# A change to a kernel

A Trainium2 kernel in raw Bass. Each change is traced through the code before it is run; then its result is given, and at the end why.

## The inputs

From the reference program:

~~~python
kernel_name = 'mk_adaln_d1_jaxref_r4_ba4b26'
_drawn_inputs = setup_inputs
def setup_inputs(seed: int=0):
    np.random.seed(seed)
    _w = jnp.asarray
    def _L0_attn_setup():
        import jax, jax.numpy as jnp
        import numpy as np
        NUM_HEADS = 16
        key = jax.random.key(seed)
        k1, k2, k3, k4 = jax.random.split(key, 4)
        B, N, D = (4, 512, 256)
        inputs = jax.random.normal(k1, (B, N, D), dtype=jnp.float32)
        w_in = jax.random.normal(k2, (3 * D, D), dtype=jnp.float32) * D ** (-0.5)
        w_out = jax.random.normal(k3, (D, D), dtype=jnp.float32) * D ** (-0.5)
        b_out = jax.random.normal(k4, (D,), dtype=jnp.float32) * 0.02
        return {'inputs': inputs, 'w_in': w_in, 'w_out': w_out, 'b_out': b_out}
    _L0_attn_in = _L0_attn_setup()
    def _L0_ffn_setup():
        import jax, jax.numpy as jnp
        import numpy as np
        DIM = 256
        def _reference_tuple_inner(x, W_r, W_k, W_v, mu_r, mu_k):
            B, T, C = x.shape
            x_prev = jnp.concatenate([jnp.zeros((B, 1, C), x.dtype), x[:, :-1, :]], axis=1)
            xr = mu_r * x + (1.0 - mu_r) * x_prev
            xk = mu_k * x + (1.0 - mu_k) * x_prev
            r = jax.nn.sigmoid(jnp.einsum('btc,dc->btd', xr, W_r))
            k = jnp.einsum('btc,dc->btd', xk, W_k)
            k_act = jnp.square(jax.nn.relu(k))
            out = r * jnp.einsum('btc,dc->btd', k_act, W_v)
            new_state = x[:, -1, :]
            return (out, new_state)
        key = jax.random.key(seed)
        ks = jax.random.split(key, 6)
        B, T, C = (8, 512, DIM)
        x = jax.random.normal(ks[0], (B, T, C), dtype=jnp.float32)
        s = 1.0 / np.sqrt(C)
        W_r = jax.random.uniform(ks[1], (C, C), jnp.float32, -s, s)
        W_k = jax.random.uniform(ks[2], (C, C), jnp.float32, -s, s)
        W_v = jax.random.uniform(ks[3], (C, C), jnp.float32, -s, s)
        mu_r = jax.random.uniform(ks[4], (C,), jnp.float32)
        mu_k = jax.random.uniform(ks[5], (C,), jnp.float32)
        return {'x': x, 'W_r': W_r, 'W_k': W_k, 'W_v': W_v, 'mu_r': mu_r, 'mu_k': mu_k}
    _L0_ffn_in = _L0_ffn_setup()
    _L0_c = _w((lambda *s: np.random.randn(*s).astype(np.float32) * 0.05)(8, 256))
    _L0_wmod = _w((lambda *s: np.random.randn(*s).astype(np.float32) * 0.05)(256, 6 * 256) * 256 ** (-0.5))
    _d = {'L0_attn_inputs': _L0_attn_in['inputs'], 'L0_attn_w_in': _L0_attn_in['w_in'], 'L0_attn_w_out': _L0_attn_in['w_out'], 'L0_attn_b_out': _L0_attn_in['b_out'], 'L0_ffn_W_r': _L0_ffn_in['W_r'], 'L0_ffn_W_k': _L0_ffn_in['W_k'], 'L0_ffn_W_v': _L0_ffn_in['W_v'], 'L0_ffn_mu_r': _L0_ffn_in['mu_r'], 'L0_ffn_mu_k': _L0_ffn_in['mu_k'], 'L0_c': _L0_c, 'L0_wmod': _L0_wmod}
    _x0 = _d['L0_attn_inputs']
    _d['L0_attn_inputs'] = jax.random.normal(jax.random.fold_in(jax.random.key(seed), 1), (8, 1024, 256), dtype=_x0.dtype)
    del _x0
    return _d
def setup_inputs(seed=0):
    import zlib
    import numpy as np
    out = dict(_drawn_inputs(seed))
    spreads = {}
    factors = {'L0_attn_b_out': 25.454,
     'L0_ffn_W_r': 8.0,
     'L0_ffn_W_k': 3.02,
     'L0_ffn_W_v': 2.769,
     'L0_ffn_mu_r': 8.0,
     'L0_ffn_mu_k': 5.006}
    for name, (base, spread) in spreads.items():
        noise = np.random.default_rng([zlib.crc32(name.encode()), seed]).standard_normal(out[name].shape)
        drawn = base * np.exp(spread * noise) if base else spread * noise
        out[name] = jnp.asarray(drawn.astype(out[name].dtype))
    for name, factor in factors.items():
        out[name] = (out[name] * factor).astype(out[name].dtype)
    return out
~~~

## The kernel

This version passes the check below. Parts that the changes do not touch are left out, as marked.

~~~python
from contextlib import ExitStack
import concourse.bass as bass
from concourse import mybir
F32 = mybir.dt.float32
F32R = mybir.dt.float32r
BF16 = mybir.dt.bfloat16
I32 = mybir.dt.int32
ALU = mybir.AluOpType
ACT = mybir.ActivationFunctionType
AX_X = mybir.AxisListType.X
P = 128
B, N, D, H = 8, 1024, 256, 16
HD = D // H
KC = D // P
NT = N // P
G = 4
HALF = 512
QT = 256
STEPS = 12
EPS = 1e-5
SCALE = float(HD) ** -0.5
MASKED = -3.0e38
Q_PARTS = (0, 0, 0, 1, 1, 2)
K_PARTS = (0, 1, 2, 0, 1, 0)
ROWS = len(Q_PARTS) * HD
MROWS = 3
# ... lines 27 to 32 stand in the diff
        spans = [(0, P * (i + 1))] if i < 4 else [(0, HALF), (HALF, P * (i + 1))]
        for second, (k0, k1) in enumerate(spans):
            width = k1 - k0
            heads = min(G, HALF // width)
            heads = 1 if heads == 3 else heads
            units += [(i, range(h, h + heads), k0, k1, second) for h in range(0, G, heads)]
# ... lines 39 to 49 stand in the diff
BACK_STEPS = dict(zip(BACK_UNITS, (2, 5, 9, 10, 13)))
BACK_END = 15
TAIL_LAG = 5
W_QK, W_V, W_O, W_R, W_K, W_F = 0, 1024, 1536, 2048, 2560, 3072
W_ALL = 3584
def build(nc, x, w_in_t, w_out_t, b_out, w_r_t, w_k_t, w_v_t, mu_r, mu_k, c_t, wmod, out):
    x_tiles = x.rearrange("b (t p) c -> b p t c", p=P)
    out_tiles = out.rearrange("b (t p) c -> b p t c", p=P)
    def wait(eng, sem, value):
        if not (isinstance(value, int) and value <= 0):
            eng.wait_ge(sem, value)
    with ExitStack() as ctx:
        def sb(name, shape, dt=F32):
            return ctx.enter_context(nc.sbuf_tensor(name, shape, dt))
        def ps(name, shape, dt=F32):
            return ctx.enter_context(nc.psum_tensor(name, shape, dt))
        def sem(name):
            return ctx.enter_context(nc.semaphore(name))
        passed = {name: sem(f"passed_{name}") for name in ("sp", "pool", "dve")}
        def wait_apart(eng, name, semaphore, value):
# ... lines 70 to 77 stand in the diff
        w_hi = sb("w_hi", [P, W_ALL], F32R)
        w_lo = sb("w_lo", [P, W_ALL], F32R)
# ... lines 80 to 85 left out
        mod_t = sb("mod_t", [P, B * 8])
# ... lines 87 to 90 left out
        q_stack = [sb(f"q_stack{i}", [ROWS + MROWS, G, N], BF16) for i in range(2)]
        k_stack = [sb(f"k_stack{i}", [ROWS + MROWS, G, N], BF16) for i in range(2)]
        q_parts = [sb(f"q_part{i}", [P, N], BF16) for i in range(3)]
        k_parts = [sb(f"k_part{i}", [P, N], BF16) for i in range(3)]
        qk_rest = sb("qk_rest", [P, HALF])
        v_ones = sb("v_ones", [P, NT, H, HD, 2])
        weights = sb("weights", [P, 2, G, HALF])
# ... lines 98 to 138 left out
        recip_rows = [nc.dram_tensor(f"recip_rows{i}", (H, HALF), F32, kind="Internal").ap() for i in range(2)]
# ... lines 140 to 147 left out
        mod_ready = sem("mod_ready")
        gates_done = sem("gates_done")
# ... lines 150 to 156 stand in the diff
        max_split = sem("max_split")
        max_placed = [sem(f"max_placed{i}") for i in range(2)]
        cols_ready = sem("cols_ready")
        exp_done = sem("exp_done")
# ... lines 161 to 181 left out
        parts_done = sem("parts_done")
# ... lines 183 to 209 left out
        wmod_sb = weights[:].rearrange("p a h n -> p (a h n)")[:, 0:KC * 6 * D].rearrange("p (k n) -> p k n", k=KC)
# ... lines 211 to 218 left out
        def attends(kind):
            return kind in ("start", "second", "mid", "last")
        def fronts(kind):
            return kind in ("first", "start", "second", "mid")
        def backs(kind):
            return kind in ("second", "mid", "last", "drain")
        def has_rows(kind, s):
            return fronts(kind) if s == G - 1 else attends(kind)
        def has_late(kind, s):
            return backs(kind) if s == 0 else attends(kind)
        def pipeline(eng, body):
# ... lines 230 to 235 left out
            body(B, "drain")
        def timeline(b, kind):
            if kind == "drain":
                for t in range((G - 1) * TAIL_LAG + BACK_END):
                    at = [(b - 1, G - 1, t + STEPS)] + [(b, s, t - TAIL_LAG * s) for s in range(G)]
                    yield 0, t, [(bb, s, u) for bb, s, u in at if 0 <= u < BACK_END]
                return
            for s in range(G):
                for t in range(STEPS):
                    at = []
                    if s > 0 and backs(kind):
                        at.append((b, s - 1, t + STEPS))
                    if s == 0 and kind in ("mid", "last"):
                        at.append((b - 1, G - 1, t + STEPS))
# ... lines 250 to 257 stand in the diff
            return b * (UNITS * G) + (UNITS * (s + 1) + u)
        def quarters(b, s):
            return b * G + (s - G)
        def front_unit(b, kind, s, t):
            if s == 0 and attends(kind):
# ... lines 263 to 275 left out
        def back_unit(bb, s, u):
            for name, step in BACK_STEPS.items():
                if u == step:
                    return name, quarters(bb, s) + 1
            return None
        def dense_units(b, kind):
            units = []
# ... lines 283 to 291 left out
        BEFORE = {"start": "first", "second": "start", "mid": "second", "last": "mid", "drain": "last"}
        def gaps(t):
            first, n = sum(PER_STEP[:t]), PER_STEP[t]
            out = [[] for _ in range(5)]
            for k in range(n):
                out[k * 5 // n].append(first + k)
            return out
# ... lines 299 to 302 left out
        def _(sp):
# ... lines 304 to 307 left out
            sp.dma_start(wmod_sb, wmod.rearrange("(k p) n -> p k n", p=P)).then_inc(small_loaded, 16)
            sp.dma_start(c_sb.rearrange("p (k b) -> p k b", k=KC),
                         c_t.rearrange("(k p) b -> p k b", p=P)).then_inc(small_loaded, 16)
            with nc.allow_non_contiguous_dma("two short columns"):
                sp.dma_start(mus[:, 0, :], mu_r.rearrange("(k p) -> p k", p=P)).then_inc(small_loaded, 16)
                sp.dma_start(mus[:, 1, :], mu_k.rearrange("(k p) -> p k", p=P)).then_inc(small_loaded, 16)
            sp.dma_start(b_rows, b_out.rearrange("(a n) -> a n", a=1).partition_broadcast(B)
                         .rearrange("q a n -> q (a n)")).then_inc(small_loaded, 16)
            sp.wait_ge(gates_done, 1)
            sp.dma_start(gate_rows, gate_out.rearrange("p a n -> p (a n)")).then_inc(gate_stored, 16)
            sp.wait_ge(gate_stored, 16)
# ... lines 319 to 333 stand in the diff
                sp.dma_start(att[64 * (s % 2):64 * (s % 2) + 64, s // 2, cols],
                             val_out[half][0:P:2, :]).then_inc(att_placed[half], 16)
                sp.dma_start(sums[half][32 * s:32 * s + 32, :],
                             val_out[half][1:P:32, :]).then_inc(att_placed[half], 16)
            def spread_recips(b, half):
                hold(recip_done, b * 2 + (half + 1))
                sp.dma_start(recip_rows[half].rearrange("h n -> (h n)").rearrange("(p n) -> p n", p=P),
                             sums[half][:]).then_inc(recip_stored[half], 16)
                hold(recip_stored[half], b * 16 + 16)
                hold(att_done, b * 2 + half)
                for c in range(KC):
                    rows = recip_rows[half][8 * c:8 * c + 1, :]
                    sp.dma_start(recips[:, c, :], bass.AP(tensor=rows.tensor, offset=rows.offset,
                                                          ap=[[HALF, 8], [0, HD], [1, HALF]])
                                 ).then_inc(recip_in[half], 16)
            def load_residual(b, s):
                if isinstance(b, int) and b == B:
                    hold(val_done, val_index(b, 0, 0) - 1)
                    sp.dma_start(xq_tail[s], x_tiles[b - 1, :, 2 * s:2 * s + 2, :]).then_inc(xq_tail_in[s], 16)
# ... lines 353 to 356 left out
            def load_gates(b):
                hold(x1_done, quarters(b, 0))
                sp.dma_start(gates_att[:].rearrange("p a n -> p (a n)"),
                             gate_rows[bass.ds(b - 1, 1), 0:2 * D].partition_broadcast(P)).then_inc(gates_att_in, 16)
            def load_mix_gate(b):
                hold(out_done, quarters(b, 0))
                sp.dma_start(gates_mix[:], gate_rows[bass.ds(b - 1, 1), 2 * D:3 * D].partition_broadcast(P)
                             ).then_inc(gates_mix_in, 16)
# ... lines 365 to 371 stand in the diff
                        for quarter in range(G) if kind == "drain" else [s]:
                            load_residual(b, quarter)
                    if has_late(kind, s):
                        if s == 1:
                            hold(att_done, b * 2)
                        if s == 0:
# ... lines 378 to 383 stand in the diff
                    if attends(kind):
                        hold(max_done, unit_index(b, s - 1, MT1) + 1)
# ... lines 386 to 391 stand in the diff
                    if attends(kind):
                        if s == 0:
                            hold(att_done, b * 2 - 1)
                        place_values(b, s, 0)
                    if has_rows(kind, s):
                        hold(max_done, unit_index(b, s, MT0) + 1)
# ... lines 398 to 403 stand in the diff
            for i in range(2):
                sp.wait_ge(out_stored[i], 16 * 2 * (B - 1))
            sp.wait_ge(out_stored_tail, 16 * G)
        @block.gpsimd
        def _(pool):
# ... lines 409 to 422 left out
            def rstd(var, mv, out_t, mv_done, var_done, rstd_done, count):
                wait_apart(pool, "pool", mv_done, count)
                nc.gpsimd.tensor_scalar(var[:], mv[:, :, 1], EPS, None, ALU.add).then_inc(var_done, 1)
# ... lines 426 to 432 stand in the diff
            def front(b, kind, s, t):
# ... lines 434 to 441 stand in the diff
                    nc.gpsimd.tensor_tensor(side[2][:, cols], qk_rest[:], side[1][:, cols],
                                            ALU.subtract).then_inc(parts_done, 1)
                if unit and unit[0] == "transposed":
                    _, k, count = unit
                    cols = slice(QT * k, QT * (k + 1))
                    pool.wait_ge(free["transposed"], count)
                    nc.gpsimd.tensor_tensor(h_lo[:, :, cols], h_full[:], h_hi[:, :, cols].bitcast(F32),
                                            ALU.subtract).then_inc(h_lo_done, 1)
                if s == 1 and fronts(kind) and t + 2 in T_STEPS:
                    k = T_STEPS.index(t + 2)
                    rstd(var_a, mv_a, rstd_a, mv_a_done, var_a_done, rstd_a_done, b * 4 + (4 + k + 1))
            def back(b, s, u):
# ... lines 454 to 470 left out
                if u == 6:
                    now, before = h2[s % 2], h2[1 - s % 2]
# ... lines 473 to 475 left out
                    else:
                        nc.gpsimd.tensor_copy(now[:, :, 0:1], before[:, :, QT:QT + 1]).then_inc(prev_col_done, 1)
# ... lines 478 to 481 left out
                if u == 8:
                    wait(pool, ready["key"], q)
# ... lines 484 to 502 left out
            def body(b, kind):
                for s, t, at in timeline(b, kind):
# ... lines 505 to 507 left out
                    for item in at:
                        back(*item)
            pipeline(nc.gpsimd, body)
        @block.scalar
        def _(act):
            act.wait_ge(w_loaded, 96)
            nc.scalar.activation(w_hi[:], w_raw, ACT.Copy).then_inc(w_hi_done, 1)
# ... lines 515 to 527 stand in the diff
                nc.scalar.activation(val_out[half][:], val_ps[:], ACT.Copy).then_inc(val_copied, 1)
            def front(b, kind, s, t):
                unit = front_unit(b, kind, s, t)
                if not unit:
                    return
                name, k, count = unit
                act.wait_ge(ready[name], count)
                if name == "v":
                    if k == 0:
                        wait(act, val_done, val_index(b, 0, 0))
                    nc.scalar.activation(v_ones[:, 2 * k:2 * k + 2, :, :, 0],
                                         dense_ps[:].rearrange("p a (h d) -> p a h d", h=H), ACT.Copy
                                         ).then_inc(free["v"], 1)
# ... lines 541 to 549 stand in the diff
                        act.wait_ge(mod_a_done, b + 2)
                    wait(act, h_lo_done, count - 1)
                    for c in range(KC):
                        nc.scalar.activation(h_full[:, c, :], dense_ps[:, c, :], ACT.Identity,
                                             bias=mod_front[:, c:c + 1], scale=mod_front[:, 2 + c:3 + c])
                    for c in range(KC):
                        last = nc.scalar.activation(h_hi[:, c, QT * k:QT * (k + 1)], dense_ps[:, c, :],
                                                    ACT.Identity, bias=mod_front[:, c:c + 1],
                                                    scale=mod_front[:, 2 + c:3 + c])
                    last.then_inc(free["transposed"], 1)
            def back(b, s, u):
                q = quarters(b, s)
                if u == 1:
                    act.wait_ge(att_done, b * 2 - (1 if s < 2 else 0))
                    wait(act, ready["out"], q)
                    nc.scalar.activation(o_hi[:], att_n[:, :, QT * s:QT * (s + 1)], ACT.Copy).then_inc(o_hi_done, 1)
                if u == 6:
                    act.wait_ge(ready["norm"], q + 1)
                    if s == 0:
                        act.wait_ge(mod_c_done, b)
                    for c in range(KC):
                        last = nc.scalar.activation(h2[s % 2][:, c, 1:1 + QT], dense_ps[:, c, :], ACT.Identity,
                                                    bias=mod_back[:, c:c + 1], scale=mod_back[:, 2 + c:3 + c])
                    last.then_inc(free["norm"], 1)
                if u == 8:
                    wait(act, ready["key"], q)
                    for m in range(2):
                        act.wait_ge(mixed_done, q * 2 + (m + 1))
                        nc.scalar.activation(mix_hi[:, m], mixed[:, m], ACT.Copy).then_inc(mix_hi_done, 1)
                if u == 10:
                    act.wait_ge(ready["recept"], q + 1)
                    wait(act, free["value"], q)
                    nc.scalar.activation(recept[:], dense_ps[:], ACT.Tanh, scale=0.5).then_inc(free["recept"], 1)
                if u == 11:
                    act.wait_ge(ready["key"], q + 1)
                    nc.scalar.activation(k_relu[:], dense_ps[:], ACT.Relu).then_inc(free["key"], 1)
                    act.wait_ge(free["key"], q + 1)
                    wait(act, ready["value"], q)
                    nc.scalar.activation(k_sq[:], k_relu[:], ACT.Square)
# ... lines 589 to 600 stand in the diff
                        copy_values(b, s, 0)
                    front(b, kind, s, t)
            pipeline(nc.scalar, body)
        @block.vector
        def _(dve):
            for i in range(2):
                nc.vector.memset(k_stack[i][ROWS:ROWS + MROWS, :, :], 1.0)
# ... lines 608 to 610 left out
            nc.vector.scalar_tensor_tensor(c_silu, c_tanh, 1.0, c_sb, ALU.add, ALU.mult).then_inc(setup_chain, 1)
            dve.wait_ge(setup_chain, 1)
# ... lines 613 to 619 stand in the diff
                last = nc.vector.tensor_scalar(mods[:, :, i:i + 2], mods[:, :, i:i + 2], 1.0, None, ALU.add)
            last.then_inc(setup_done, 1)
            gate_in = dense_flat[0:B, :]
# ... lines 623 to 639 left out
            dve.wait_ge(gate_stored, 16)
            nc.vector.memset(zero_col[:], 0.0).then_inc(setup_done, 1)
# ... lines 642 to 648 stand in the diff
                    wait(dve, max_placed[half], (b * G + (s + 1)) * 48)
                    nc.vector.tensor_copy(max_rows[half][:], bank[:].bitcast(BF16)[0:3 * G, 0:HALF]
                                          ).then_inc(max_done, 1)
# ... lines 652 to 654 left out
                nc.vector.reduce_max(dest, bank[:, 0:len(heads) * (k1 - k0)].rearrange(
                    "p (h k) -> p h k", h=len(heads)), AX_X).then_inc(max_done, 1)
                if u == FIRST_HALF - 1:
# ... lines 658 to 660 left out
            def split_max(b, s, half, upto):
                chain = b * (7 * G) + (7 * (s + 1) + 3 * half)
                dve.wait_ge(max_done, upto)
                src = max_a[:, 4 * half:4 * half + 4]
                parts = max_parts[half]
# ... lines 666 to 669 left out
                nc.vector.tensor_scalar(parts[:, :, 0:G], src, -1.0, None, ALU.mult).then_inc(max_chain, 1)
# ... lines 671 to 674 left out
                nc.vector.tensor_copy(parts[:, :, G:2 * G], max_rest[:]).then_inc(max_chain, 1)
# ... lines 676 to 692 left out
            def front(b, kind, s, t):
# ... lines 694 to 697 left out
                if t + 1 in T_STEPS:
                    k = T_STEPS.index(t + 1)
                    wait(dve, ready["transposed"], b * 4 + (4 + k))
# ... lines 701 to 707 left out
                                    b * 4 + (4 + k + 1))
            def rest_of_qk(b, kind, s, t):
# ... lines 710 to 720 stand in the diff
                nc.vector.reciprocal(sums[half][:], sums[half][:]).then_inc(recip_done, 1)
            def back(b, s, u):
                q = quarters(b, s)
                xr = residual(b, s)
                if u == 0 and s < 2:
                    dve.wait_ge(recip_in[s], b * 32)
                    wait(dve, o_lo_done, quarters(b, 0) - (2 if s == 0 else 0))
                    cols = slice(HALF * s, HALF * (s + 1))
                    nc.vector.tensor_tensor(att_n[:, :, cols], att[:, :, cols], recips[:], ALU.mult
                                            ).then_inc(att_done, 1)
                if u == 0 and s == 0:
                    nc.vector.tensor_copy(mod_back[:], mod_t[:, bass.ds(b * 8 - 4, 4)]).then_inc(mod_c_done, 1)
                if u == 3:
                    dve.wait_ge(ready["out"], q + 1)
                    ga = gates_att[:, 0:1, :].broadcast_to([P, 2, D])
                    nc.vector.tensor_tensor(gated[:], dense_ps[:], ga, ALU.mult).then_inc(free["out"], 1)
                    dve.wait_ge(free["out"], q + 1)
                    dve.wait_ge(xb_done, q + 1)
                    nc.vector.tensor_tensor(xr, xr, gated[:], ALU.add).then_inc(x1_done, 1)
                if u == 4:
                    dve.wait_ge(x1_done, q + 1)
                    layernorm_stats(xr, stats_c, mv_c, stats_c_done, mv_c_done, q + 1)
                if u == 5:
                    wait(dve, ready["norm"], q)
                    layernorm_apply(xr, mv_c, rstd_c, xn_c, rstd_c_done, xn_c_done, q + 1)
                if u == 7:
                    dve.wait_ge(diff_done, q + 1)
                    wait(dve, mix_lo_done, q * 2)
                    for m in range(2):
                        for c in range(KC):
                            last = nc.vector.scalar_tensor_tensor(
                                mixed[:, m, c, :], h2_diff[:, c, :], mus[:, m, c:c + 1],
                                h2[s % 2][:, c, 0:QT], ALU.mult, ALU.add)
                        last.then_inc(mixed_done, 1)
                if u == 14:
                    dve.wait_ge(ready["value"], q + 1)
                    wait(dve, out_done, q)
                    nc.vector.scalar_tensor_tensor(mix_out[:], recept[:], 1.0, dense_ps[:], ALU.add, ALU.mult
                                                   ).then_inc(free["value"], 1)
            def body(b, kind):
                for s, t, at in timeline(b, kind):
                    units = gaps(t) if has_rows(kind, s) else [[]] * 5
                    if t == 1 and attends(kind):
                        maximum(b, s - 1, MT1)
                    for u in units[0]:
                        maximum(b, s, u)
                    for item in at:
                        back(*item)
                    front(b, kind, s, t)
                    for u in units[1] + units[2] + units[3]:
                        maximum(b, s, u)
                    rest_of_qk(b, kind, s, t)
                    for u in units[4]:
                        maximum(b, s, u)
                    if t == 8 and s == G - 1 and attends(kind):
# ... lines 776 to 780 left out
        def _(pe):
            pe.wait_ge(silu_done, 1)
# ... lines 783 to 789 stand in the diff
                    last = nc.tensor.matmul(dense_ps[0:B, i, :], silu[:, c, :], wmod_sb[:, c, col:col + D],
                                            start=(c == 0), stop=(c == KC - 1))
# ... lines 792 to 813 stand in the diff
                    for i in range(4):
                        last = nc.tensor.transpose(bank[:].bitcast(BF16)[0:3 * G, P * i:P * (i + 1)],
                                                   max_parts[half][:, i, :], ident_bf[:])
                    last.then_inc(rows_ready, 1)
                    return
                i, heads, k0, k1, _ = ORDER[u]
                width = k1 - k0
                stack = (s + 1) % 2
                diagonal = k1 == P * (i + 1)
                for n, h in enumerate(heads):
                    end = n == len(heads) - 1
                    last = nc.tensor.matmul(bank[:, n * width:(n + 1) * width],
                                            q_stack[stack][0:ROWS, h, P * i:P * (i + 1)],
                                            k_stack[stack][0:ROWS, h, k0:k1],
                                            start=(n == 0), stop=(end and not diagonal), skip_group_check=True)
                    if diagonal:
                        last = nc.tensor.matmul(bank[:, (n + 1) * width - P:(n + 1) * width], ident_bf[:],
                                                causal[:], start=False, stop=end, skip_group_check=True)
                last.then_inc(rows_ready, 1)
            def values(b, s, t):
                q0, q1, j = COL_STEPS[t]
                base = 0 if t < 4 else HALF
# ... lines 836 to 842 stand in the diff
                    pe.wait_ge(free["v"], b * 4 + {0: 1, 2: 2, 8: 4}[t])
                for h in range(G):
                    last = nc.tensor.matmul(val_ps[32 * h:32 * h + 32, q0 - base:q1 - base],
                                            v_ones[:, j, G * s + h].rearrange("p d a -> p (d a)"),
                                            weights[:, t % 2, h, 0:q1 - q0],
                                            start=(j == 0), stop=(q0 == P * j and q1 == q0 + P),
                                            skip_group_check=True)
                last.then_inc(val_done, 1)
# ... lines 851 to 855 left out
                return last
# ... lines 857 to 863 stand in the diff
                               lambda c: h_hi[:, c, cols], lambda c: h_lo[:, c, cols])
# ... lines 865 to 870 left out
            def tokens_times(a_hi, a_lo, at):
                for i in range(2):
                    cols = slice(P * i, P * (i + 1))
# ... lines 874 to 876 left out
            def front(unit):
                name, k, count = unit
                if name == "v":
                    for i in range(2):
                        cols = slice(P * (2 * k + i), P * (2 * k + i + 1))
# ... lines 882 to 891 left out
            def back(b, s, u):
                unit = back_unit(b, s, u)
                if not unit:
                    return
                name, count = unit
                if name == "out":
                    pe.wait_ge(o_lo_done, count)
                    last = tokens_times(o_hi[:], o_lo[:], W_O)
                if name == "norm":
                    pe.wait_ge(xn_c_done, count)
                    last = transposes(xn_c)
                if name == "recept":
                    pe.wait_ge(mix_lo_done, count * 2 - 1)
                    last = tokens_times(mix_hi[:, 0], mix_lo[:, 0], W_R)
                if name == "key":
                    pe.wait_ge(mix_lo_done, count * 2)
                    for m in range(KC):
                        last = product(dense_ps[:, m, :], w(w_hi, W_K, D, P * m, P * (m + 1)),
                                       w(w_lo, W_K, D, P * m, P * (m + 1)),
                                       lambda c: mix_hi[:, 1, c, :], lambda c: mix_lo[:, 1, c, :])
                if name == "value":
                    pe.wait_ge(k_lo_done, count)
                    last = tokens_times(k_hi[:], k_lo[:], W_F)
                last.then_inc(ready[name], 1)
            def body(b, kind):
                dense = dense_units(b, kind)
                before = [None] if kind == "first" else [dense_units(b - 1, BEFORE[kind])[-1]]
                def claim_dense():
                    if before[0]:
# ... lines 921 to 955 stand in the diff
    import concourse.bacc as bacc
    from concourse.bass_utils import run_bass_kernel_spmd
    w_in = np.asarray(inputs["L0_attn_w_in"])
    by_head = w_in[:2 * D].reshape(2, H // G, G, HD, D).transpose(0, 1, 3, 2, 4).reshape(2 * D, D)
# ... lines 960 to 978 left out
~~~

## The check

Each version is built for the chip and then run in the instruction-level simulator with its race detector on. The run must end, and the outputs must be finite and agree with the reference within bounds. A version can fail by a data race, a semaphore race, a deadlock, NaN or inf, wrong values, a read of memory that it has not written, or a refusal by the build. The simulator fills memory that was never written with NaN and refuses most reads of bytes that still belong to an earlier tile. The race detector takes semaphore waits and drains, with what follows from them, as order. Queue order serves between TensorE's matmuls and transposes, except in the row-tile case below; on another engine it does not order a compute instruction's write after an earlier compute instruction's read, whatever the distance. It also counts as data races, when nothing orders them, two engines on one PSUM bank and 32-partition quadrant, reads included; two matmuls from different row tiles of one tiling mode into one bank and quadrant; and two Pool instructions in which different Q7 cores both read or both write the same 16 partitions, the cores being counted from each operand's start partition. A wait on an engine's compute instruction covers its earlier compute instructions. Most reads of SBUF or PSUM bytes last written under another tensor's name are refused, padding included.

## Change 1, to the kernel above

~~~diff
--- before.py
+++ after.py
@@ -27,6 +27,10 @@
 FILL = 2 * len(Q_PARTS) * 16
 COL_STEPS = [(P * j, HALF, j) for j in range(4)] + [(max(HALF, P * j), N, j) for j in range(NT)]
 DIAGONAL = [t for t, (q0, _, j) in enumerate(COL_STEPS) if q0 == P * j]
+COL_HEADS = [{1: 4, 2: 2, 3: 1, 4: 1}[(q1 - q0) // P] for q0, q1, _ in COL_STEPS]
+COL_FIRST = [sum(G // n for n in COL_HEADS[:t]) for t in range(STEPS + 1)]
+COLS = COL_FIRST[STEPS]
+MT0_AFTER = 3
 def row_units():
     units = []
     for i in range(NT):
@@ -39,11 +43,11 @@
     return units
 ROW_UNITS = row_units()
 FIRST_HALF = sum(1 for u in ROW_UNITS if u[0] < 4)
-MT0 = FIRST_HALF + 3
+MT0 = FIRST_HALF + MT0_AFTER
 ORDER = ROW_UNITS[:MT0] + ["mt0"] + ROW_UNITS[MT0:]
 MT1 = len(ORDER)
 UNITS = MT1 + 1
-PER_STEP = [0, 0, 3, 2, 5, 5, 5, 5, 5, 4, 3, 2]
+PER_STEP = [4, 3, 2, 2, 4, 4, 4, 4, 4, 3, 3, 2]
 assert sum(PER_STEP) == len(ORDER)
 V_STEPS, QK_STEPS, T_STEPS = (0, 1, 2, 3), (4, 6, 7, 8), (4, 6, 8, 11)
 BACK_UNITS = ("out", "norm", "recept", "key", "value")
@@ -70,8 +74,8 @@
             if not (isinstance(value, int) and value <= 0):
                 eng.wait_ge(semaphore, value)
                 eng.sem_inc(passed[name], 1)
-        col_ps = [ps(f"col_ps{i}", [P, 2, HALF]) for i in range(2)]
-        row_ps = [ps(f"row_ps{i}", [P, HALF]) for i in range(2)]
+        col_ps = [ps(f"col_ps{i}", [P, HALF]) for i in range(3)]
+        row_ps = [ps(f"row_ps{i}", [P, HALF]) for i in range(3)]
         val_ps = ps("val_ps", [P, HALF])
         dense_ps = ps("dense_ps", [P, 2, QT])
         dense_flat = dense_ps[:].rearrange("p a n -> p (a n)")
@@ -150,7 +154,7 @@
         gate_stored = sem("gate_stored")
         setup_done = sem("setup_done")
         ones_done = sem("ones_done")
-        stack_filled = [sem(f"stack_filled{i}") for i in range(2)]
+        stack_filled = [[sem(f"stack_filled{i}_half{h}") for h in range(2)] for i in range(2)]
         rows_ready = sem("rows_ready")
         max_done = sem("max_done")
         max_chain = sem("max_chain")
@@ -250,8 +254,14 @@
                     if backs(kind):
                         at.append((b, s, t))
                     yield s, t, [(bb, ss, u) for bb, ss, u in at if u < BACK_END]
-        def exp_index(b, s, t, pair):
-            return b * (24 * G) + (24 * s + 2 * t + pair)
+        def exp_index(b, s, c):
+            return b * (COLS * G) + (COLS * s + c)
+        def bank_of(position, period):
+            before = [p for p in range(position)][-3:]
+            if position >= 3:
+                return position % 3, len(before)
+            last = max(p for p in range(period) if p % 3 == position)
+            return position, position + period - last
         def val_index(b, s, t):
             return b * (STEPS * G) + (STEPS * s + t)
         def unit_index(b, s, u):
@@ -319,15 +329,17 @@
             sp.wait_ge(setup_done, 3)
             def hold(semaphore, value):
                 wait_apart(sp, "sp", semaphore, value)
-            def fill_stacks(b, s):
-                buf = (s + 1) % 2
-                hold(cols_ready, exp_index(b, s, 0, 0))
-                hold(parts_done, b * 8 + (12 if s == 3 else 4 if s == 0 else 8))
-                lo = 64 * ((s + 1) % 2)
-                for side, parts, which in ((q_stack, q_parts, Q_PARTS), (k_stack, k_parts, K_PARTS)):
+            def fill_stacks(b, s, half, sides):
+                buf = s % 2
+                hold(cols_ready, exp_index(b, s - 2, COLS if half else COL_FIRST[8]))
+                hold(parts_done, b * 8 + (8 * (s // 4) + 4 * (s % 4 // 2) + 2 * (half + 1)))
+                lo = 64 * (s % 2)
+                cols = slice(HALF * half, HALF * (half + 1))
+                for side in sides:
+                    stack, parts, which = ((q_stack, q_parts, Q_PARTS), (k_stack, k_parts, K_PARTS))[side]
                     for r, part in enumerate(which):
-                        sp.dma_start(side[buf][HD * r:HD * (r + 1), :, :],
-                                     parts[part][lo:lo + 64, :]).then_inc(stack_filled[buf], 16)
+                        sp.dma_start(stack[buf][HD * r:HD * (r + 1), :, cols],
+                                     parts[part][lo:lo + 64, cols]).then_inc(stack_filled[buf][half], 16)
             def place_values(b, s, half):
                 hold(val_copied, b * (2 * G) + (2 * s + half + 1))
                 cols = slice(HALF * half, HALF * (half + 1))
@@ -365,7 +377,7 @@
             def body(b, kind):
                 for s in range(1 if kind == "drain" else G):
                     if has_rows(kind, s):
-                        fill_stacks(b, s)
+                        fill_stacks(b, s + 1, 1, (0,))
                     if backs(kind) and s == 0:
                         load_gates(b)
                     if backs(kind):
@@ -378,6 +390,8 @@
                             place_values(b - 1, G - 1, 1)
                         else:
                             place_values(b, s - 1, 1)
+                    if has_rows(kind, s) and not attends(kind):
+                        fill_stacks(b, s + 1, 1, (1,))
                     if fronts(kind) and s == (1 if kind == "first" else 0):
                         hold(xn_a_done, b * 4 + 4)
                         sp.dma_start(xa[:], x_tiles[bass.ds(b + 1, 1)]).then_inc(xa_in, 16)
@@ -386,6 +400,8 @@
                         for part in range(3):
                             sp.dma_start(q_stack[s % 2][ROWS + part:ROWS + part + 1, :, HALF:N],
                                          max_rows[1][G * part:G * part + G, :]).then_inc(max_placed[1], 16)
+                        if has_rows(kind, s):
+                            fill_stacks(b, s + 1, 1, (1,))
                     if backs(kind) and s == 0:
                         load_mix_gate(b)
                         spread_recips(b - 1, 1)
@@ -398,6 +414,8 @@
                         for part in range(3):
                             sp.dma_start(q_stack[(s + 1) % 2][ROWS + part:ROWS + part + 1, :, 0:HALF],
                                          max_rows[0][G * part:G * part + G, :]).then_inc(max_placed[0], 16)
+                    if fronts(kind) if s >= 2 else attends(kind):
+                        fill_stacks(b, s + 2, 0, (0, 1))
                     if attends(kind) and s == G - 1:
                         spread_recips(b, 0)
             pipeline(nc.sync, body)
@@ -426,7 +444,7 @@
                 pool.wait_ge(var_done, count)
                 nc.gpsimd.tensor_tensor(out_t[:], var[:], neg_half[:], ALU.pow).then_inc(rstd_done, 1)
             def select(b, s, t):
-                wait_apart(pool, "pool", exp_done, exp_index(b, s, t, 1) + 1)
+                wait_apart(pool, "pool", exp_done, exp_index(b, s, COL_FIRST[t + 1]))
                 w = weights[:, t % 2, :, 0:P]
                 nc.gpsimd.affine_select(out=w, in_=w, compare_op=ALU.is_ge, fill=0.0, base=0,
                                         pattern=[[0, G], [1, P]], channel_multiplier=-1).then_inc(sel_done, 1)
@@ -434,8 +452,8 @@
                 unit = front_unit(b, kind, s, t)
                 if unit and unit[0] == "qk":
                     _, k, count = unit
-                    side = q_parts if k % 4 < 2 else k_parts
-                    cols = slice(HALF * (k % 2), HALF * (k % 2 + 1))
+                    side = (q_parts, k_parts)[k % 2]
+                    cols = slice(HALF * (k % 4 // 2), HALF * (k % 4 // 2 + 1))
                     wait_apart(pool, "pool", free["qk"], count)
                     nc.gpsimd.tensor_copy(side[1][:, cols], qk_rest[:]).then_inc(part2_done, 1)
                     pool.wait_ge(part2_done, count)
@@ -515,13 +533,17 @@
             act.wait_ge(small_loaded, 80)
             nc.scalar.activation(c_tanh, c_sb, ACT.Tanh, scale=0.5).then_inc(tanh_done, 1)
             act.wait_ge(setup_done, 3)
-            def exps(b, s, t, pair):
+            def exps(b, s, t, c):
                 q0, q1, _ = COL_STEPS[t]
-                act.wait_ge(cols_ready, exp_index(b, s, t, pair) + 1)
-                if pair == 0:
+                n = COL_HEADS[t]
+                h = (c - COL_FIRST[t]) * n
+                act.wait_ge(cols_ready, exp_index(b, s, c) + 1)
+                if h == 0:
                     wait(act, val_done, val_index(b, s, t) - 1)
-                nc.scalar.activation(weights[:, t % 2, 2 * pair:2 * pair + 2, 0:q1 - q0],
-                                     col_ps[pair][:, :, 0:q1 - q0], ACT.Exp, scale=SCALE).then_inc(exp_done, 1)
+                bank, _ = bank_of(COLS * s + c, COLS * G)
+                nc.scalar.activation(weights[:, t % 2, h:h + n, 0:q1 - q0],
+                                     col_ps[bank][:, 0:n * (q1 - q0)].rearrange("p (h q) -> p h q", h=n),
+                                     ACT.Exp, scale=SCALE).then_inc(exp_done, 1)
             def copy_values(b, s, half):
                 act.wait_ge(val_done, val_index(b, s, 12 if half else 4))
                 wait(act, att_placed[half], (b * G + s) * 32)
@@ -541,9 +563,10 @@
                 if name == "qk":
                     if k % 4 == 0:
                         for i in range(2):
-                            wait(act, stack_filled[i], (b * 2 + (1 if s == 0 else 2)) * FILL)
-                    side = q_parts if k % 4 < 2 else k_parts
-                    nc.scalar.activation(side[0][:, HALF * (k % 2):HALF * (k % 2 + 1)], dense_flat, ACT.Copy
+                            for half in range(2):
+                                wait(act, stack_filled[i][half], (b * 2 + (1 if s == 0 else 2)) * FILL)
+                    side, half = (q_parts, k_parts)[k % 2], k % 4 // 2
+                    nc.scalar.activation(side[0][:, HALF * half:HALF * (half + 1)], dense_flat, ACT.Copy
                                          ).then_inc(part1_done, 1)
                 if name == "transposed":
                     if k == 0:
@@ -589,12 +612,13 @@
                     nc.scalar.activation(k_hi[:], k_relu[:], ACT.Square).then_inc(k_hi_done, 1)
             def body(b, kind):
                 for s, t, at in timeline(b, kind):
-                    if attends(kind):
-                        exps(b, s, t, 0)
+                    units = range(COL_FIRST[t], COL_FIRST[t + 1]) if attends(kind) else ()
+                    for c in units[:len(units) // 2]:
+                        exps(b, s, t, c)
                     for item in at:
                         back(*item)
-                    if attends(kind):
-                        exps(b, s, t, 1)
+                    for c in units[len(units) // 2:]:
+                        exps(b, s, t, c)
                     if t == 0 and has_late(kind, s):
                         copy_values(*((b - 1, G - 1) if s == 0 else (b, s - 1)), 1)
                     if t == 4 and attends(kind):
@@ -613,7 +637,7 @@
             nc.vector.tensor_scalar(c_silu, c_silu, 0.5, None, ALU.mult).then_inc(silu_done, 1)
             dve.wait_ge(mod_ready, 1)
             mods = mod_t[:].rearrange("p (b i) -> p b i", i=8)
-            nc.vector.tensor_copy(mods, col_ps[0][:, 0, 0:8 * B].rearrange("p (i b) -> p b i", b=B)
+            nc.vector.tensor_copy(mods, col_ps[0][:, 0:8 * B].rearrange("p (i b) -> p b i", b=B)
                                   ).then_inc(setup_chain, 1)
             dve.wait_ge(setup_chain, 2)
             for i in (2, 6):
@@ -642,7 +666,7 @@
             dve.wait_ge(setup_done, 3)
             def maximum(b, s, u):
                 at = unit_index(b, s, u)
-                bank = row_ps[u % 2]
+                bank = row_ps[bank_of(UNITS * ((s + 1) % G) + u, UNITS * G)[0]]
                 dve.wait_ge(rows_ready, at + 1)
                 if u == MT1 or ORDER[u] == "mt0":
                     half = int(u == MT1)
@@ -710,11 +734,11 @@
                 unit = front_unit(b, kind, s, t)
                 if unit and unit[0] == "qk":
                     _, k, count = unit
-                    side = q_parts if k % 4 < 2 else k_parts
+                    side, half = (q_parts, k_parts)[k % 2], k % 4 // 2
                     dve.wait_ge(part1_done, count)
                     wait(dve, parts_done, count - 1)
                     nc.vector.tensor_tensor(qk_rest[:], dense_flat,
-                                            side[0][:, HALF * (k % 2):HALF * (k % 2 + 1)],
+                                            side[0][:, HALF * half:HALF * (half + 1)],
                                             ALU.subtract).then_inc(free["qk"], 1)
             def reciprocals(b, half):
                 dve.wait_ge(att_placed[half], b * (32 * G) + 32 * G)
@@ -783,7 +807,7 @@
             silu = c_silu.rearrange("p (k b) -> p k b", k=KC)
             for i, col in enumerate((0, P, D, D + P, 3 * D, 3 * D + P, 4 * D, 4 * D + P)):
                 for c in range(KC):
-                    nc.tensor.matmul(col_ps[0][:, 0, B * i:B * (i + 1)], wmod_sb[:, c, col:col + P], silu[:, c, :],
+                    nc.tensor.matmul(col_ps[0][:, B * i:B * (i + 1)], wmod_sb[:, c, col:col + P], silu[:, c, :],
                                      start=(c == 0), stop=(c == KC - 1))
             for i, col in enumerate((2 * D, 5 * D)):
                 for c in range(KC):
@@ -792,22 +816,27 @@
             last.then_inc(mod_ready, 1)
             pe.wait_ge(consts_done, 1)
             pe.wait_ge(setup_done, 3)
-            def score_columns(b, s, t, pair):
+            def score_columns(b, s, t, c):
                 q0, q1, j = COL_STEPS[t]
-                if pair == 0 and t in (0, 4):
+                n = COL_HEADS[t]
+                if c in (0, COL_FIRST[4]):
                     pe.wait_ge(max_placed[t // 4], b * (48 * G) + 48 * (s + 1))
-                wait(pe, exp_done, exp_index(b, s, t, pair) - 1)
-                for h in range(2):
-                    last = nc.tensor.matmul(col_ps[pair][:, h, 0:q1 - q0],
-                                            k_stack[s % 2][:, 2 * pair + h, P * j:P * (j + 1)],
-                                            q_stack[s % 2][:, 2 * pair + h, q0:q1], start=True, stop=True)
+                bank, ago = bank_of(COLS * s + c, COLS * G)
+                wait(pe, exp_done, exp_index(b, s, c) + (1 - ago))
+                for i in range(n):
+                    h = (c - COL_FIRST[t]) * n + i
+                    last = nc.tensor.matmul(col_ps[bank][:, i * (q1 - q0):(i + 1) * (q1 - q0)],
+                                            k_stack[s % 2][:, h, P * j:P * (j + 1)],
+                                            q_stack[s % 2][:, h, q0:q1], start=(i == 0), stop=(i == n - 1),
+                                            skip_group_check=True)
                 last.then_inc(cols_ready, 1)
             def row_unit(b, s, u):
                 at = unit_index(b, s, u)
-                bank = row_ps[u % 2]
-                if u == 0:
-                    pe.wait_ge(stack_filled[(s + 1) % 2], (b * 2 + ((s + 1) // 2 + 1)) * FILL)
-                wait(pe, max_done, at - 1)
+                number, ago = bank_of(UNITS * ((s + 1) % G) + u, UNITS * G)
+                bank = row_ps[number]
+                if u in (0, FIRST_HALF):
+                    pe.wait_ge(stack_filled[(s + 1) % 2][int(u > 0)], (b * 2 + ((s + 1) // 2 + 1)) * FILL)
+                wait(pe, max_done, at + (1 - ago))
                 if u == MT1 or ORDER[u] == "mt0":
                     half = int(u == MT1)
                     pe.wait_ge(max_split, b * (2 * G) + (2 * (s + 1) + half + 1))
@@ -836,7 +865,7 @@
                 if t in DIAGONAL:
                     pe.wait_ge(sel_done, b * (8 * G) + (8 * s + DIAGONAL.index(t) + 1))
                 else:
-                    pe.wait_ge(exp_done, exp_index(b, s, t, 1) + 1)
+                    pe.wait_ge(exp_done, exp_index(b, s, COL_FIRST[t + 1]))
                 if t in (0, 4):
                     wait(pe, val_copied, b * (2 * G) + (2 * s + t // 4))
                 if s == 0 and t in (0, 2, 8):
@@ -857,7 +886,7 @@
             def w(part, at, n, lo=0, hi=None):
                 return lambda c: part[:, at + c * n + lo:at + c * n + (n if hi is None else hi)]
             def qk_unit(chunk, k):
-                side, half = k // 2, k % 2
+                side, half = k % 2, k // 2
                 at = D * side + P * chunk
                 cols = slice(HALF * half, HALF * (half + 1))
                 return product(dense_flat, w(w_hi, W_QK, 512, at, at + P), w(w_lo, W_QK, 512, at, at + P),
@@ -921,35 +950,36 @@
                         pe.wait_ge(free[before[0][2]], before[0][3])
                     before[0] = dense.pop(0)
                 for s, t, at in timeline(b, kind):
-                    units = gaps(t) if has_rows(kind, s) else [[]] * 5
-                    if attends(kind):
-                        score_columns(b, s, t, 0)
-                        if t == 1:
-                            row_unit(b, s - 1, MT1)
-                    for u in units[0]:
-                        row_unit(b, s, u)
-                    if attends(kind):
-                        score_columns(b, s, t, 1)
-                    for u in units[1]:
-                        row_unit(b, s, u)
-                    if t > 0 and attends(kind):
-                        values(b, s, t - 1)
-                    if t == 0 and has_late(kind, s):
-                        values(b - 1, G - 1, STEPS - 1) if s == 0 else values(b, s - 1, STEPS - 1)
-                    for u in units[2]:
-                        row_unit(b, s, u)
+                    cols = attends(kind)
+                    late = (b, s, t - 1) if t else (b - 1, G - 1, STEPS - 1) if s == 0 else (b, s - 1, STEPS - 1)
+                    has_values = cols if t else has_late(kind, s)
                     unit = front_unit(b, kind, s, t)
+                    backs_now = [item for item in at if back_unit(*item)]
+                    work = (4 * cols + 4 * has_values + 6 * bool(unit) + 6 * len(backs_now)) or 1
+                    rows = iter(range(sum(PER_STEP[:t]), sum(PER_STEP[:t + 1])) if has_rows(kind, s) else ())
+                    total, state = (PER_STEP[t] if has_rows(kind, s) else 0), [0, 0]
+                    def rows_after(amount):
+                        state[0] += amount
+                        while state[1] < min(total, (total * state[0] + work // 2) // work):
+                            row_unit(b, s, next(rows))
+                            state[1] += 1
+                    if t == 1 and cols:
+                        row_unit(b, s - 1, MT1)
+                    for c in range(COL_FIRST[t], COL_FIRST[t + 1]) if cols else ():
+                        score_columns(b, s, t, c)
+                        rows_after(COL_HEADS[t])
+                    if has_values:
+                        values(*late)
+                        rows_after(4)
                     if unit:
                         claim_dense()
                         front(unit)
-                    for u in units[3]:
-                        row_unit(b, s, u)
-                    for item in at:
-                        if back_unit(*item):
-                            claim_dense()
-                            back(*item)
-                    for u in units[4]:
-                        row_unit(b, s, u)
+                        rows_after(6)
+                    for item in backs_now:
+                        claim_dense()
+                        back(*item)
+                        rows_after(6)
+                    rows_after(work)
             pipeline(nc.tensor, body)
 def kernel(**inputs):
     import numpy as np
~~~

### Trace

1. Hunks, in the diff's order.
 - Constants: `COL_HEADS`, `COL_FIRST`, `COLS` and `MT0_AFTER` are new, and `PER_STEP` changes from `[0, 0, 3, ...]` to `[4, 3, 2, 2, 4, ...]`.
 - PSUM: `col_ps` becomes three one-bank tensors, `row_ps` three.
 - `stack_filled` is split per buffer and half.
 - `exp_index` counts units; `bank_of` picks a bank and a distance.
 - SP: `fill_stacks` works on halves and sides, and is called at four places.
 - Pool: `select` waits on a unit count; the qk side/half order is swapped.
 - ACT: `exps` runs per unit; the qk guard covers four semaphores.
 - DVE: mods copy, `maximum` bank, qk slices.
 - PE: mods matmuls, `score_columns`, `row_unit`, `values` wait, `qk_unit`, and the loop body with `rows_after`.

2. Counts. The widths in `COL_STEPS` are 512, 384, 256, 128, then five of 512, then 384, 256, 128. Units per step are 4, 4, 2, 1, 4, 4, 4, 4, 4, 4, 2, 1, so `COLS` = 38. Each unit is at most 512 fp32 wide: one bank. `FIRST_HALF` = 1+2+4+4 = 11 and the second half has 5+6+8+8 = 27, giving 38 row units. `ORDER` has 39 entries, `MT1` = 39 and `UNITS` = 40. The new `PER_STEP` sums to 39, so the assert holds.

3. PSUM space: 3 + 3 + `val_ps` + `dense_ps` = 8 banks, exactly the 8 that exist.

4. Does `bank_of` give the right distance at the wrap? The column period is 152. Position 0 reuses bank 0 from 150 (distance 2), position 1 reuses bank 1 from 151 (2), position 2 reuses bank 2 from 149 (5). Later positions use 3. `exp_index(b, s, c) + (1 - ago)` asks for the count just past that user. PE issues columns in index order, so the column rotation is sound. The row period is 160: distances 1, 4, 4, then 3. These too are right, provided row units are issued in index order.

5. Column matmuls within one bank: `start=(i == 0)` clears the bank's bits. The later heads write disjoint columns whose bits are clear and overwrite. For n = 4 at width 128 that is columns 0:128 to 384:512. The values are right.

6. Stack halves: may `fill_stacks(b, s + 2, 0, (0, 1))` overwrite half 0 too early? It holds `cols_ready` at `COL_FIRST[8]`, which covers t = 0..7, the last readers of k columns 0:512 and q columns 0:512. Steps 8 to 11 read j = 4..7 and q from 512 up. Half 1 waits for all `COLS` of the previous user. For b=-1, s=3 the call names group 5, buffer 1, and `row_unit` for b=0, s=0 waits on `stack_filled[1][0]` at 1*FILL. FILL = 192 = 12 DMAs of 16 per half. The hold closes it.

7. qk order: k = 0..3 now means q half 0, k half 0, q half 1, k half 1. ACT, Pool, DVE and `qk_unit` all use side `k % 2` and the half from `k // 2`. The `parts_done` hold ends in `2 * (half + 1)`, matching two units per half.

8. Are row units still issued in index order? `unit_index(b, s, u)` is `b * 160 + 40 * (s + 1) + u`, so `MT1` of s-1 has the index just before u=0 of s. PE issues it at `if t == 1 and cols: row_unit(b, s - 1, MT1)`. With the old `PER_STEP`, steps 0 and 1 had no rows. Now step 0 has four. The same inversion is in DVE's body: `gaps(0)` yields u0..u3, and `maximum(b, s - 1, MT1)` comes at t == 1.

9. Run b=0, s=0. Block b=-1, s=3 issued u=0..38, so `rows_ready` = 39, and `max_done` reaches 39. At t=0 `work` = 4 + 6 = 10. `rows_after` issues u0 after the second column unit, u1 after the fourth, and u2, u3 after the `v` unit.
 - u0: index 40, bank 1, needs `max_done` >= 38. `rows_ready` becomes 40.
 - DVE u0 waits `rows_ready` >= 41, met by u1 (index 41, bank 2, needs 39).
 - u2: index 42, bank 0, needs 40, met by DVE u0.
 - u3: index 43, bank 1, needs 41, met by DVE u1. `rows_ready` is now 43.
 - DVE u2 needs 43, now met, and reads bank 0.

10. At t=1 PE issues `MT1` of s=-1: index 39, position 39, bank 0, needing only `max_done` >= 37, plus `max_split` for an earlier group's half. Neither wait covers DVE's `reduce_max` of u2, whose completion would be `max_done` = 42. The strongest earlier row wait was 41, from u3. For kind "start" no late values unit intervenes, and the `v` unit's dense claim preceded u2. So the four transposes write bank 0 while nothing orders DVE's read of bank 0 before them. The Trainium skill's PSUM page calls TensorE writing and VectorE reading one bank and quadrant together a collision. It also says the chip does not arbitrate it.

11. Could this instead hang? DVE u3 needs `rows_ready` >= 44, which `MT1` supplies (43 + 1). PE's `MT1` does not need u3. The call that makes `max_split` for half 1 is in lines left out. The printed `upto` wait on earlier maxima gives no cycle.

12. Consumers of the count are wrong too. SP places the second-half maxima after `hold(max_done, unit_index(b, s - 1, MT1) + 1)`, which is 40 here. DVE's u0 now raises `max_done` to 40, long before `maximum(b, s - 1, MT1)` writes `max_rows[1]` at t=1. The DMAs into `q_stack[0]` read `max_rows[1]` with no order against that `tensor_copy`, and on this first trip the rows may not be written at all. In the simulator unwritten bytes would be NaN. DVE's guard on `max_placed[1]` asks 0 here, so it orders nothing.

13. Other places, briefly. `values` waits `exp_index(b, s, COL_FIRST[t + 1])`, the count after the step's last unit. `select` uses the same count and `weights` slot. ACT's first unit of a step (`h == 0`) waits `val_done` for the slot's earlier reader. The mods copy reads `col_ps[0]` columns 0:64 under the same name that PE writes.

14. Weighing. The row-unit inversion occurs in the first attending step on every schedule. It leaves the bank 0 write against the DVE read, and the SP read against the DVE write of `max_rows[1]`, both unordered. Stale or NaN data is a consequence that depends on timing, while the missing order does not. The forecast is a data race, with a read of unwritten `max_rows[1]` or NaN as the nearest alternative.

Verdict before the run: it fails with a data race (chance of passing: 5 in 100).

### Result

The version read memory that it had not written, or went out of bounds.

~~~text
RuntimeError: Attempt to read data for sbuf tensor max_rows1 (id: 38) accessed memory that's uninitialized
~~~

## Trying a fix

Step 12 found this read, and step 8 the inversion: `max_rows1` in the message is `max_rows[1]`, read by SP once `max_done` is 40. The transposes and maximum of `MT1` must precede the next u0 on PE and DVE, so both move to step 0.

~~~diff
--- before.py
+++ after.py
@@ -785,5 +785,5 @@
                 for s, t, at in timeline(b, kind):
                     units = gaps(t) if has_rows(kind, s) else [[]] * 5
-                    if t == 1 and attends(kind):
+                    if t == 0 and attends(kind):
                         maximum(b, s - 1, MT1)
                     for u in units[0]:
@@ -964,5 +964,5 @@
                             row_unit(b, s, next(rows))
                             state[1] += 1
-                    if t == 1 and cols:
+                    if t == 0 and cols:
                         row_unit(b, s - 1, MT1)
                     for c in range(COL_FIRST[t], COL_FIRST[t + 1]) if cols else ():
~~~

Both engines now take index 39 before 40, so `max_done` = 40 means that `max_rows[1]` is written, and the bank distances hold. `PER_STEP` stays. The main risk is a deadlock: PE now waits for `max_split` at step 0, and the second-half call of `split_max` is in left-out lines, likely right after the last row unit. A hidden fault in the stack halves or dense order weighs less. Chance of passing: 80 in 100.

The patched version passed the check.

The run confirms the order of `MT1` before u0 on PE and DVE, and that the deadlock forecast as the main risk does not occur; where `split_max` is called for the second half stays a guess at left-out lines. The patch cures the fault and keeps `PER_STEP`. It gives up an overlap: PE waits for `max_split` before its step-0 columns, and `MT1` could likely follow the first column unit, still ahead of u0. The patched version was not run on a chip.

## Why change 1 failed

A hold for index + 1 covers a row unit only if no later unit can raise the count in its place. That rule is the code's own count arithmetic in `unit_index`.

Before the change, `PER_STEP` gave steps 0 and 1 no rows, so `MT1` at step 1 still came first. A chip would be harmed too: the wait no longer covers the producer, so the DMA can fetch stale maxima.

The trace in hindsight. Steps 8 and 12 reached the cause; step 14 picked the wrong kind of failure. It held that "Stale or NaN data is a consequence that depends on timing, while the missing order does not", assuming that an unordered pair is reported before an unwritten read.

The printed code pointed the other way. On this first trip no earlier `MT1` exists, so `max_rows[1]` holds nothing. SP is released by DVE's u0. DVE must still pass u1, u2 and u3, which wait for `rows_ready` of 42, 43 and 44, before it writes. The 44th increment comes from PE's own late `MT1`. An early read was therefore likely, though the detector's order of reporting is not printed.

The bank 0 hazard of step 10 recounts correctly: u2 at position 42, `MT1` at position 39, its wait 37. The failing run did not report it. The patched version does not have it, since `MT1` now precedes the new rows there too.

To carry over. When a change of pacing adds work to steps that had none, check that every unit is still issued in the order its semaphore index assumes. If a count released early guards a buffer's first-ever write, weigh an unwritten read above a race report.
